# A change to a kernel

A Trainium2 kernel in raw Bass. Each change is traced through the code before it is run; then its result is given, and at the end why.

## The inputs

From the reference program:

~~~python
kernel_name = 'mk_macaron_d1_jaxref_r8_39ad1c'
~~~

The reference program's inputs, by name, type and shape:

~~~text
L0_attn_x: float32 [2, 1024, 128]
L0_attn_Wq: float32 [128, 128]
L0_attn_Wk: float32 [128, 128]
L0_attn_Wv: float32 [128, 128]
L0_attn_Wb: float32 [128, 4]
L0_attn_qc_w: float32 [128, 4]
L0_attn_kc_w: float32 [128, 4]
L0_attn_vc_w: float32 [128, 4]
L0_attn_fir_s: float32 [4, 32, 3]
L0_attn_fir_l: float32 [4, 32, 31]
L0_attn_gW1: float32 [640, 64]
L0_attn_gb1: float32 [64]
L0_attn_gW2: float32 [64, 4]
L0_attn_gb2: float32 [4]
L0_attn_temp: float32 [4]
L0_attn_eps_floor: float32 [4, 4]
L0_attn_onorm_w: float32 [32]
L0_attn_Wo: float32 [128, 128]
L0_ffn_gate_w: float32 [128, 8]
L0_ffn_gate_b: float32 [8]
L0_ffn_w1: float32 [8, 128, 512]
L0_ffn_b1: float32 [8, 512]
L0_ffn_w2: float32 [8, 512, 128]
L0_ffn_b2: float32 [8, 128]
~~~

## The kernel

This version passes the check below. Parts that the changes do not touch are left out, as marked.

~~~python
from contextlib import ExitStack
import concourse.bass as bass
from concourse import mybir
F32 = mybir.dt.float32
I32 = mybir.dt.int32
ALU = mybir.AluOpType
ACT = mybir.ActivationFunctionType
AX = mybir.AxisListType
P = 128
BANK = 512
LN_EPS = 1e-5
class Steps:
    def __init__(self, sem):
        self.sem, self.n = sem, 0
class Chain:
    def __init__(self, eng, steps):
        self.eng, self.steps, self.sem = eng, steps, steps.sem
# ... lines 18 to 24 left out
    def wait(self):
        self.eng.wait_ge(self.sem, self.n)
    def step(self, ins):
        self.link(ins)
        self.wait()
def moe_ffn(nc, rep, cst, mem, banks, NT, NE, F, lead=None):
    D = P
    FC = F // P
    MAXT = NT + NE - 1
# ... lines 34 to 48 stand in the diff
            return ctx.enter_context(nc.sbuf_tensor(f"{name}_{rep}", shape, dt))
        sems = []
# ... lines 51 to 57 stand in the diff
        rstd = sb("rstd", [P, NT])
        lg = sb("lg", [P, NT, NE])
        ex = sb("ex", [P, NT, NE])
        pb = sb("pb", [P, NT, NE])
# ... lines 62 to 64 left out
        first = sb("first", [P, NT])
        base = sb("base", [P, NC + 1, NE])
# ... lines 67 to 76 left out
        past = sb("past", [P, MAXT, NE])
        jump = sb("jump", [P, MAXT, NE])
        eoff = sb("eoff", [P, MAXT])
        etile = sb("etile", [P, MAXT], I32)
# ... lines 81 to 94 stand in the diff
        shifted, exp_done = sem("shifted"), sem("exp_done")
        onehot_ready = sem("onehot_ready")
        ranks_done, ranks_read = sem("ranks_done"), sem("ranks_read")
        pos_ready = sem("pos_ready")
# ... lines 99 to 105 stand in the diff
        h_psum, h_ready = sem("h_psum"), sem("h_ready")
# ... lines 107 to 126 stand in the diff
            for e in experts:
                r = eng.value_load(padrow[0:1, e:e + 1], min_val=0, max_val=NE * CAP - P)
                eng.dma_start(xsort[bass.ds(r, P), :], pad[:]).then_inc(pads_in, 16)
        with nc.Block() as block:
            @block.sync
# ... lines 132 to 138 stand in the diff
                    lead["store_pad"](sp, pad)
                store_pads(sp, range(0, NE, 2))
                sp.wait_ge(scattered, 16 * NT)
                sp.wait_ge(pads_in, 16 * NE)
# ... lines 143 to 149 stand in the diff
                if rep == 0:
                    lead["load_attn"](sp)
                sp.wait_ge(y_stored, 16 * MAXT)
                if not last:
                    xnext = mem["xnext"].rearrange("(t p) d -> p t d", p=P)
                    for c in range(NC):
                        sp.dma_start(X[:, tiles(c), :], xnext[:, tiles(c), :]).then_inc(mem["x_back"][c], 16)
# ... lines 157 to 163 stand in the diff
                gp.iota(base[:, 0, :], [[CAP, NE]], base=0, channel_multiplier=0, allow_small_or_imprecise_dtypes=True).then_inc(ranks_read, 1)
                if rep == 0:
                    gp.wait_ge(mem["numbered"], 1)
                for c in range(NC):
                    gp.wait_ge(pos_ready, c + 1)
                    for t in range(c * CT, (c + 1) * CT):
                        gp.indirect_dma_start(xsort, bass.IndirectOffsetOnAxis(pos[:, t:t + 1], 0),
                                              xr[:, t, :], None).then_inc(scattered, 16)
# ... lines 172 to 181 stand in the diff
                def turn(c):
                    for t in range(c * CT, (c + 1) * CT):
                        pe.wait_ge(xn_ready, t + 1)
                        if t % CT == 0 and c >= 2:
                            pe.wait_ge(xnT_ready, c - 1)
                        tr = pe.transpose(pT[c % 2][:, t % CT * P:(t % CT + 1) * P], xr[:, t, 0:D], ident[:])
                    tr.then_inc(xnT_psum, 1)
                def logits(c):
# ... lines 190 to 197 stand in the diff
                def ranks(c):
                    pe.wait_ge(onehot_ready, c + 1)
                    if c >= 2:
                        pe.wait_ge(ranks_read, c)
                    pe.matmul(pRank[c % 2][:, 0:CT * NE], before[:], onehot[:, tiles(c), :], start=True, stop=False, skip_group_check=True)
                    for k in range(CT):
                        mm = pe.matmul(pRank[c % 2][:, (k + 1) * NE:(CT + 1) * NE], ones[:],
                                       onehot[:, c * CT + k, :].unsqueeze(1).to_broadcast([P, CT - k, NE]),
# ... lines 206 to 309 stand in the diff
                def shift(c):
                    ve.wait_ge(gate_done, c + 1)
                    if c == 0 and rep == 0:
                        ve.wait_ge(mem["small_in"], 64)
                        ve.wait_ge(mem["consts"], 3)
                    ch.step(ve.tensor_tensor(lg[:, tiles(c), :], pGate[c % 2][:, 0:CT * NE].rearrange("p (t e) -> p t e", e=NE),
                                             gb[:].unsqueeze(1).to_broadcast([P, CT, NE]), ALU.add))
                    ch.step(ve.tensor_reduce(mx[:, tiles(c)], lg[:, tiles(c), :], AX.X, ALU.max))
                    ve.tensor_tensor(lg[:, tiles(c), :], lg[:, tiles(c), :], ebc(mx[:, tiles(c)]), ALU.subtract).then_inc(shifted, 1)
                def choose(c):
                    ve.wait_ge(exp_done, c + 1)
                    part = pb[:, tiles(c), :]
                    ch.step(ve.scalar_tensor_tensor(part, ex[:, tiles(c), :], 1.0, cst["falling"][:].unsqueeze(1).to_broadcast([P, CT, NE]),
                                                    ALU.is_ge, ALU.mult))
                    ch.step(ve.tensor_reduce(first[:, tiles(c)], part, AX.X, ALU.max))
                    ve.tensor_tensor(onehot[:, tiles(c), :], part, ebc(first[:, tiles(c)]), ALU.is_equal).then_inc(onehot_ready, 1)
                    ch.step(ve.tensor_reduce(den[:, tiles(c)], ex[:, tiles(c), :], AX.X, ALU.add))
                    ch.step(ve.reciprocal(den[:, tiles(c)], den[:, tiles(c)]))
                    ve.tensor_scalar(xr[:, tiles(c), D + 1], den[:, tiles(c)], 0.5, None, ALU.mult)
                def place(c):
                    ve.wait_ge(ranks_done, c + 1)
                    ve.wait_ge(ranks_read, c + 1)
                    ve.wait_ge(onehot_ready, c + 1)
                    part = slot[:, tiles(c), :]
                    ch.step(ve.tensor_tensor(part, pRank[c % 2][:, 0:CT * NE].rearrange("p (t e) -> p t e", e=NE),
                                             base[:, c, :].unsqueeze(1).to_broadcast([P, CT, NE]), ALU.add))
                    ve.tensor_tensor(base[:, c + 1, :], pRank[c % 2][:, CT * NE:(CT + 1) * NE], base[:, c, :], ALU.add).then_inc(ranks_read, 1)
# ... lines 337 to 356 stand in the diff
                ve.tensor_copy(padrow[:], base[:, NC, :]).then_inc(padrow_ready, 1)
                ch.step(ve.tensor_tensor(cnt[:], base[:, NC, :], base[:, 0, :], ALU.subtract))
                ch.step(ve.tensor_tensor(over[:], cnt[:].unsqueeze(2).to_broadcast([P, NE, NT]),
                                         cst["tilestart"][:, 0:NT].unsqueeze(1).to_broadcast([P, NE, NT]), ALU.is_gt))
# ... lines 361 to 366 left out
                ch.step(ve.tensor_reduce(row0f[:], jump[:], AX.X, ALU.add))
                ch.step(ve.tensor_tensor(row0f[:], row0f[:], cst["tilestart"][:], ALU.add))
                ch.step(ve.tensor_scalar(row0f[:], row0f[:], float(NE * CAP), None, ALU.min))
                ve.tensor_copy(row0[:], row0f[:]).then_inc(row0_ready, 1)
# ... lines 371 to 415 stand in the diff
def moments(ve, X, mem, ch, first, end, arrived=None):
    stats, mv = mem["stats"], mem["mv"]
    for n in range(first, end):
        if arrived is not None and n % 4 == 0:
            ve.wait_ge(arrived[n // 4], 16)
        bs = ve.bn_stats(stats[:, n, :], X[:, n, :])
    ch.step(bs)
    for n in range(first, end):
        ag = ve.bn_aggr(mv[:, n, :], stats[:, n, :])
    ch.step(ag)
def attn_project(nc, cst, mem, banks, B, L, NH, done):
    NT, NG, TB = B * L // P, B * L // BANK, 4
    DK = P // NH
    X, XN, XNT = mem["X"], mem["XN"], mem["XNT"]
    QT, KT, KBT, K, KB, V, VB, VP = (mem[n] for n in ("QT", "KT", "KBT", "K", "KB", "V", "VB", "VP"))
    ident = cst["ident"]
    TAPS, PAD, SHIFT = cst["convw"].shape[2], VP.shape[2] - L, 32
    with ExitStack() as ctx:
        def sb(name, shape, dt=F32):
            return ctx.enter_context(nc.sbuf_tensor(f"a_{name}", shape, dt))
        def sem(name):
            return ctx.enter_context(nc.semaphore(f"a_{name}"))
        vare, rstd = sb("vare", [P, NT]), sb("rstd", [P, NT])
# ... lines 439 to 448 left out
        var_ready, std_ready, xn_ready = sem("var_ready"), sem("std_ready"), sem("xn_ready")
# ... lines 450 to 466 left out
        with nc.Block() as block:
            @block.tensor
            def _(pe):
                for t in range(NT):
# ... lines 471 to 473 left out
                    tr = pe.transpose(banks[t // TB % 2][:, t % TB * P:(t % TB + 1) * P], XN[:, t, :], ident[:])
                    if t % TB == TB - 1:
                        tr.then_inc(xnT_psum, 1)
# ... lines 477 to 485 left out
                for t in range(NT):
                    mm = pe.matmul(banks[7][:, t * NH:(t + 1) * NH], XNT[:, t * P:(t + 1) * P], cst["wb"][:], start=True, stop=True)
                mm.then_inc(beta_psum, 1)
                def raw(w):
                    for g in range(NG):
# ... lines 491 to 493 left out
                        else:
                            pe.wait_ge((q_ready, k_ready)[w], g * BANK // L + 1)
                        if i >= 4:
                            pe.wait_ge(raw_taken, i - 3)
                        for t in range(TB):
# ... lines 499 to 504 left out
                            tr = pe.transpose(raw_ring[i % 4][:, t * P:(t + 1) * P], src, ident[:])
                        tr.then_inc(raw_psum, 1)
                for c in range(NG):
                    pe.wait_ge(proj_taken, NG + c + 1)
                    for k in range(TAPS - 1, -1, -1):
                        back = TAPS - 1 - k
                        skip = back if c * BANK % L == 0 else 0
                        mm = pe.matmul(ring[c][:, skip:], cst["wvk"][:, k, :], XNT[:, c * BANK + skip - back:(c + 1) * BANK - back],
# ... lines 513 to 521 left out
                for w, src in enumerate((Q, K, KB)):
                    pe.wait_ge(*((norm_ready, w + 1) if w < 2 else (kb_ready, 1)))
                    for g in range(NG):
# ... lines 525 to 527 left out
                        for t in range(TB):
                            tr = pe.transpose(ring[i % 4][:, t * P:(t + 1) * P], src[:, g * TB + t, :], ident[:])
# ... lines 530 to 565 left out
                def root(w):
                    act.wait_ge(ss_ready, w + 1)
                    act.activation(rn[:, w, :, :], ss[:, w, :, :], ACT.Sqrt).then_inc(rn_ready, 1)
# ... lines 569 to 595 left out
                ve.tensor_scalar(vare[:], mem["mv"][:, :, 1], LN_EPS, None, ALU.add).then_inc(var_ready, 1)
# ... lines 597 to 599 left out
                    ve.tensor_scalar(XN[:, n, :], X[:, n, :], mem["mv"][:, n, 0:1], rstd[:, n:n + 1],
                                     ALU.subtract, ALU.mult).then_inc(xn_ready, 1)
# ... lines 602 to 642 left out
    NT, TB, DK = B * L // P, 4, P // NH
    CT = P // C
# ... lines 645 to 656 left out
        def sb(name, shape, dt=F32):
            return ctx.enter_context(nc.sbuf_tensor(f"d_{name}", shape, dt))
        def sem(name):
            return ctx.enter_context(nc.semaphore(f"d_{name}"))
# ... lines 661 to 976 left out
                    ve.tensor_tensor(SB[:, b, :], banks[2 + b][:, 0:P], cst["blk"][:], ALU.mult).then_inc(s_ready, 1)
# ... lines 978 to 991 left out
    NT, NG, TB, DK = B * L // P, B * L // BANK, 4, P // NH
    NB, NP = 4, NH // 2
    X, XNT, V, VP, FS, FL, FLt, DEL = (mem[n] for n in ("X", "XNT", "V", "VP", "FS", "FL", "FLt", "DEL"))
    PAD = VP.shape[2] - L
    R = 2 * NB * NH
    ident = cst["ident"]
    with ExitStack() as ctx:
        def sb(name, shape, dt=F32):
            return ctx.enter_context(nc.sbuf_tensor(f"m_{name}", shape, dt))
        def sem(name):
            return ctx.enter_context(nc.semaphore(f"m_{name}"))
# ... lines 1003 to 1037 left out
        def tiles(c):
            return slice(c * TB, (c + 1) * TB)
# ... lines 1040 to 1094 left out
                def logits(c):
                    pe.wait_ge(gelu_ready, (c + 1) * NP)
                    if c >= 1:
                        pe.wait_ge(logit_read, c)
                    for t in range(TB):
                        for hp in range(NP):
                            o = t * NH * NB + hp * 2 * NB
                            mm = pe.matmul(banks[3][:, o:o + 2 * NB], G[:, c % 2, hp, t * P:(t + 1) * P], cst["w2bd"][:], start=True, stop=True)
                    mm.then_inc(logit_psum, 1)
# ... lines 1104 to 1152 left out
                def gelu(c):
                    if c >= 2:
                        act.wait_ge(logit_psum, c - 1)
                    for hp in range(NP):
                        i = c * NP + hp
                        act.wait_ge(gate_psum, i + 1)
                        act.activation(G[:, c % 2, hp, :], banks[4 + i % 4][:], ACT.Gelu, bias=cst["gb1"][:, 0:1]).then_inc(gelu_ready, 1)
                def exp(c):
                    act.wait_ge(shifted, c + 1)
                    act.activation(ex[:, tiles(c), :, :], lg[:, tiles(c), :, :], ACT.Exp).then_inc(exp_done, 1)
# ... lines 1163 to 1167 left out
                def root(c):
                    act.wait_ge(os_ready, c + 1)
                    act.activation(ro[:, tiles(c), :], os_[:, tiles(c), :], ACT.Sqrt).then_inc(ro_ready, 1)
# ... lines 1171 to 1244 left out
                def logits(c):
                    l = lg[:, tiles(c), :, :].rearrange("p t h b -> p (t h) b")
                    m = mx[:, tiles(c), :].rearrange("p t h -> p (t h)")
                    ve.wait_ge(logit_psum, c + 1)
                    ve.tensor_tensor(l, banks[3][:, 0:TB * NH * NB].rearrange("p (r b) -> p r b", b=NB),
                                     cst["gb2"][:].unsqueeze(1).to_broadcast(flat), ALU.add).then_inc(logit_read, 1)
                    ve.wait_ge(logit_read, c + 1)
                    ch.step(ve.tensor_tensor(lg[:, tiles(c), :, :], lg[:, tiles(c), :, :],
                                             cst["rtemp"][:].unsqueeze(1).unsqueeze(3).to_broadcast([P, TB, NH, NB]), ALU.mult))
                    ch.step(ve.tensor_reduce(m, l, AX.X, ALU.max))
                    ve.tensor_tensor(l, l, by_row(m), ALU.subtract).then_inc(shifted, 1)
# ... lines 1256 to 1310 left out
def attn_consts(nc, stack, cst, a, banks, NH, bias_ready):
    C, DK, NB, NP = 32, P // NH, 4, NH // 2
    HID = P
    U_ = a["L0_attn_gW1"].shape[1]
    def sb(name, shape, dt=F32):
        return stack.enter_context(nc.sbuf_tensor(f"c_{name}", shape, dt))
    def sem(name):
        return stack.enter_context(nc.semaphore(f"c_{name}"))
    wm, wr, wx = (sb(n, [P, NB, NP, P]) for n in ("wm", "wr", "wx"))
# ... lines 1320 to 1323 left out
    SPAN = cst["firT"].shape[2]
    firp = sb("firp", [P, SPAN])
    firt = sb("firt", [SPAN, P])
    slide = sb("slide", [SPAN, 5 * SPAN])
    fir_in, firp_psum, firp_taken = sem("fir_in"), sem("firp_psum"), sem("firp_taken")
    tap_psum, tap_taken = sem("tap_psum"), sem("tap_taken")
    wv_scaled, wv_taken = sem("wv_scaled"), sem("wv_taken")
    slide_ready = sem("slide_ready")
    zeroed, loaded, step, masks, ps = sem("zeroed"), sem("loaded"), sem("step"), sem("masks"), sem("ps")
    wbr = cst["wbr"]
    NLOAD = [0]
    def load(sp):
        def ld(dst, src):
            sp.dma_start(dst, src).then_inc(loaded, 16)
# ... lines 1338 to 1353 left out
        sp.wait_ge(zeroed, 6)
# ... lines 1355 to 1362 left out
    def make_masks(gp):
        n = [0]
        def sel_(dst, src, op, base, pattern, cm, last=False):
            gp.wait_ge(step, n[0])
            gp.affine_select(out=dst, in_=src, compare_op=op, fill=0.0, base=base, pattern=pattern,
                             channel_multiplier=cm).then_inc(step, 1)
# ... lines 1369 to 1398 left out
        gp.tensor_copy(full[:, 1, :], cst["ident"][:]).then_inc(masks, 1)
    def make_slide(gp):
        gp.memset(slide[:], 0.0).then_inc(slide_ready, 1)
        gp.wait_ge(slide_ready, 1)
        for k in (1, 3):
            cp = gp.tensor_copy(slide[:, k * SPAN + 1:(k + 1) * SPAN + 1], cst["ident"][0:SPAN, 0:SPAN])
        cp.then_inc(slide_ready, 1)
    def clear_taps(gp):
        gp.memset(firp[:], 0.0).then_inc(zeroed, 1)
# ... lines 1408 to 1430 stand in the diff
    def zero(gp):
        for z in (wm, wr, wx, wbr, cst["w2bd"]):
            gp.memset(z[:], 0.0).then_inc(zeroed, 1)
    def finish(ve):
        ch = Chain(ve, cst["dve_steps"])
# ... lines 1436 to 1442 stand in the diff
        ve.reciprocal(cst["rtemp"][:], cst["rtemp"][:])
        ve.tensor_scalar(cst["floor"][:], cst["floor"][:], 1e-7, 0.1, ALU.max, ALU.min)
        ve.tensor_scalar(cst["wo"][:], cst["wo"][:], onrep[:, 0:1], None, ALU.mult)
# ... lines 1446 to 1454 stand in the diff
            w = (wr, wx)[i // NB]
            mm = pe.matmul(banks[0][0:8 * NH, 0:NP * P], sel[:, i, :, :].rearrange("p b h -> p (b h)"),
                           w[:, i % NB, :, :].rearrange("p n u -> p (n u)"), start=(i == 0), stop=(i == 7))
        mm.then_inc(ps, 1)
        pe.wait_ge(wv_scaled, 1)
# ... lines 1460 to 1465 stand in the diff
            sc = act.activation(wvs[:, k, :], banks[1][:, 0:P], ACT.Copy, scale=cst["convw"][:, 2, k:k + 1])
        sc.then_inc(wv_scaled, 1)
        act.wait_ge(ps, 3)
# ... lines 1469 to 1474 stand in the diff
    B, L, D = x.shape
    NT = B * L // P
    NE, _, F = a["L0_ffn_w1"].shape
    FC = F // P
    MAXT = NT + NE - 1
    NH = a["L0_attn_Wb"].shape[1]
    with ExitStack() as ctx:
        def sb(name, shape, dt=F32):
            return ctx.enter_context(nc.sbuf_tensor(name, shape, dt))
        def sem(name):
            return ctx.enter_context(nc.semaphore(name))
        banks = [ctx.enter_context(nc.psum_tensor(f"bank{i}", [P, BANK], F32)) for i in range(8)]
        WIDE, CAP = 2 * D + 2, NT * P + P
        xr = sb("xr", [P, NT, WIDE])
        X = xr[:, :, D + 2:WIDE]
        XN = xr[:, :, 0:D]
        XNT = sb("XNT", [P, NT * P])
        b1T = sb("b1T", [P, NE, FC])
        b2bc = sb("b2bc", [P, NE, D])
        cst = {
            "dve_steps": Steps(sem("dve_step")),
            "ident": sb("ident", [P, P]), "before": sb("before", [P, P]), "ones": sb("ones", [P, P]),
            "gw": sb("gw", [P, NE]), "gb": sb("gb", [P, NE]),
            "falling": sb("falling", [P, NE]), "tilestart": sb("tilestart", [P, MAXT]), "tileno": sb("tileno", [P, MAXT]),
            "blk": sb("blk", [P, P]), "mmask": sb("mmask", [P, P]),
# ... lines 1500 to 1507 left out
        xnext = nc.dram_tensor("xnext", (NT * P, D), F32, kind="Internal").ap()
        ST, ms = sb("ST", [P, NT, 2, 4, NH]), sb("ms", [P, NT, 4, NH])
        mem = {"ST": ST, "ms": ms, "stats": sb("stats", [P, NT, 6]), "mv": sb("mv", [P, NT, 2]), "X": X, "xr": xr, "XN": XN, "XNT": XNT, "b1T": b1T, "b2bc": b2bc, "a": a,
               "xsort": xsort, "xnext": xnext}
        small_in, pool_step, consts, bias_psum = (sem(n) for n in ("small_in", "pool_step", "consts", "bias_psum"))
        x_in, x_back = ([sem(f"{n}{c}") for c in range(4)] for n in ("x_in", "x_back"))
        pad_stored = sem("pad_stored")
        mem["pad_stored"], mem["numbered"], mem["bias_ready"] = pad_stored, sem("numbered"), sem("bias_ready")
        start = ctx.enter_context(ExitStack())
        b2rows = start.enter_context(nc.sbuf_tensor("b2rows", [NE, D], F32))
        b1rows = start.enter_context(nc.sbuf_tensor("b1rows", [NE * FC, P], F32))
        load, zero, make_masks, make_slide, products, take_products, finish, clear_taps, load_taps, taps, take_taps = \
# ... lines 1520 to 1522 left out
        def load_x(sp):
            for c in range(4):
                sp.dma_start(X[:, 4 * c:4 * c + 4, :], x.rearrange("b (n p) d -> p (b n) d", p=P)[:, 4 * c:4 * c + 4, :]).then_inc(x_in[c], 16)
        def store_pad(sp, pad):
            sp.dma_start(xsort[NE * CAP:NE * CAP + P, :], pad[:]).then_inc(pad_stored, 16)
        def lead_scalar(act):
            act.dma_start(cst["gw"][:], a["L0_ffn_gate_w"]).then_inc(small_in, 16)
            act.dma_start(cst["gb"][:], a["L0_ffn_gate_b"].partition_broadcast(P)).then_inc(small_in, 16)
# ... lines 1531 to 1541 stand in the diff
            gp.memset(cst["ones"][:], 1.0).then_inc(pool_step, 1)
            gp.iota(cst["falling"][:], [[-1, NE]], base=NE, channel_multiplier=0, allow_small_or_imprecise_dtypes=True)
            gp.iota(cst["tilestart"][:], [[P, MAXT]], base=0, channel_multiplier=0, allow_small_or_imprecise_dtypes=True)
            gp.iota(cst["tileno"][:], [[1, MAXT]], base=0, channel_multiplier=0, allow_small_or_imprecise_dtypes=True).then_inc(consts, 1)
            gp.wait_ge(pool_step, 2)
            gp.affine_select(out=cst["ident"][:], in_=cst["ident"][:], compare_op=ALU.not_equal, fill=1.0,
# ... lines 1548 to 1566 stand in the diff
        with ExitStack() as attn:
            PAD = 32
            def ab(name, shape):
                mem[name] = attn.enter_context(nc.sbuf_tensor(name, shape, F32))
# ... lines 1571 to 1575 left out
            with ExitStack() as delta:
                def db(name, shape):
                    mem[name] = delta.enter_context(nc.sbuf_tensor(name, shape, F32))
# ... lines 1579 to 1604 left out
~~~

## The check

Each version is built for the chip and then run in the instruction-level simulator with its race detector on. The run must end, and the outputs must be finite and agree with the reference within bounds. A version can fail by a data race, a semaphore race, a deadlock, NaN or inf, wrong values, a read of memory that it has not written, or a refusal by the build. The simulator fills memory that was never written with NaN and refuses most reads of bytes that still belong to an earlier tile. The race detector takes semaphore waits and drains, with what follows from them, as order. Queue order serves between TensorE's matmuls and transposes, except in the row-tile case below; on another engine it does not order a compute instruction's write after an earlier compute instruction's read, whatever the distance. It also counts as data races, when nothing orders them, two engines on one PSUM bank and 32-partition quadrant, reads included; two matmuls from different row tiles of one tiling mode into one bank and quadrant; and two Pool instructions in which different Q7 cores both read or both write the same 16 partitions, the cores being counted from each operand's start partition. A wait on an engine's compute instruction covers its earlier compute instructions. Most reads of SBUF or PSUM bytes last written under another tensor's name are refused, padding included.

## Change 1, to the kernel above

~~~diff
--- before.py
+++ after.py
@@ -34,15 +34,13 @@
     CAP = NT * P + P
     CT = 4
     NC = NT // CT
-    groups = [(g, min(4, MAXT - g)) for g in range(0, MAXT, 4)]
+    LOADS = [(g, min(2, MAXT - g)) for g in range(0, MAXT, 2)]
     X, xr, b1T, b2bc, a = mem["X"], mem["xr"], mem["b1T"], mem["b2bc"], mem["a"]
     XNT = mem["XNT"]
     xsort = mem["xsort"]
     last = rep == 1
     WIDE = 2 * D + 2
     NB = 4
-    FIRST = 2
-    HEAD = MAXT % NB + NB
     ident, before, ones, gw, gb = cst["ident"], cst["before"], cst["ones"], cst["gw"], cst["gb"]
     with ExitStack() as ctx:
         def sb(name, shape, dt=F32):
@@ -51,7 +49,7 @@
         def sem(name):
             sems.append(nc.alloc_semaphore(name=f"{name}_{rep}"))
             return sems[-1]
-        W1 = sb("W1", [P, NE, F])
+        W1 = sb("W1", [P, NE, F + FC])
         W2 = sb("W2", [P, NE, FC, D])
         weights_in = sem("weights_in")
         vare = sb("vare", [P, NT])
@@ -81,14 +79,12 @@
         row0f = sb("row0f", [P, MAXT])
         row0 = sb("row0", [P, MAXT], I32)
         xs = sb("xs", [P, MAXT, WIDE])
-        row = sb("row", [P, MAXT], I32)
         pad = sb("pad", [P, WIDE])
         xT = sb("xT", [P, MAXT, P])
-        b1s = sb("b1s", [P, NB, FC])
-        w1s = sb("w1s", [P, NB, F])
+        w1s = sb("w1s", [P, NB, F + FC])
         hT = sb("hT", [P, 2, FC, P])
         Y = sb("Y", [P, MAXT, D])
-        var_ready, std_ready = sem("var_ready"), sem("std_ready")
+        var_ready, std_ready, b1_ready = sem("var_ready"), sem("std_ready"), sem("b1_ready")
         xn_ready = sem("xn_ready")
         xnT_psum, xnT_ready = sem("xnT_psum"), sem("xnT_ready")
         gate_done = sem("gate_done")
@@ -99,7 +95,7 @@
         padrow_ready, pads_in = sem("padrow_ready"), sem("pads_in")
         row0_ready, etile_ready = sem("row0_ready"), sem("etile_ready")
         scattered, pad_made = sem("scattered"), sem("pad_made")
-        x_loaded = [sem(f"x_loaded{c}") for c in range(len(groups))]
+        x_loaded = [sem(f"x_loaded{c}") for c in range(len(LOADS))]
         xT_psum, xT_ready = sem("xT_psum"), sem("xT_ready")
         staged = sem("staged")
         base_ready = sem("base_ready")
@@ -107,20 +103,11 @@
         y_psum, y_ready, y_stored = sem("y_psum"), sem("y_ready"), sem("y_stored")
         pT, pGate, pRank = banks[0:2], (banks[2], banks[5]), banks[3:5]
         pX, pH, pY = banks[0:2], banks[2:4], banks[4:6]
+        mv = mem["mv"]
         def tiles(c):
             return slice(c * CT, (c + 1) * CT)
-        def each_tile(eng, body):
-            for t in range(HEAD):
-                body(t, t % NB)
-            with eng.Fori(HEAD, MAXT - 2 * NB + 1, NB) as i:
-                for k in range(NB):
-                    body(i + k, (HEAD + k) % NB)
-            for t in range(MAXT - NB, MAXT):
-                body(t, t % NB)
-        def before_tile(t, n):
-            return isinstance(t, int) and t < n
-        def exists(t):
-            return not isinstance(t, int) or t < MAXT
+        def row(t):
+            return xs[:, t, D:D + 1].bitcast(I32)
         def store_pads(eng, experts):
             eng.wait_ge(pad_made, 1)
             eng.wait_ge(padrow_ready, 1)
@@ -132,7 +119,7 @@
             def _(sp):
                 if rep == 0:
                     lead["load_x"](sp)
-                sp.dma_start(W1[:], a["L0_ffn_w1"].rearrange("e d f -> d e f")).then_inc(weights_in, 16)
+                sp.dma_start(W1[:, :, 0:F], a["L0_ffn_w1"].rearrange("e d f -> d e f")).then_inc(weights_in, 16)
                 sp.dma_start(W2[:], a["L0_ffn_w2"].rearrange("e (j f) d -> f e j d", f=P)).then_inc(weights_in, 16)
                 if rep == 0:
                     sp.wait_ge(pad_made, 1)
@@ -143,7 +130,7 @@
                 sp.wait_ge(row0_ready, 1)
                 if rep == 0:
                     sp.wait_ge(mem["pad_stored"], 16)
-                for c, (g, n) in enumerate(groups):
+                for c, (g, n) in enumerate(LOADS):
                     for t in range(g, g + n):
                         r = sp.value_load(row0[0:1, t:t + 1], min_val=0, max_val=NE * CAP)
                         sp.dma_start(xs[:, t, :], xsort[bass.ds(r, P), :]).then_inc(x_loaded[c], 16)
@@ -157,7 +144,7 @@
             @block.gpsimd
             def _(gp):
                 gp.memset(pad[:, 0:D], 0.0)
-                gp.memset(pad[:, D:D + 1], float(NT * P))
+                gp.memset(pad[:, D:D + 1].bitcast(I32), NT * P)
                 gp.memset(pad[:, D + 1:WIDE], 0.0).then_inc(pad_made, 1)
                 if rep == 0:
                     lead["gpsimd"](gp)
@@ -172,10 +159,8 @@
                 if rep == 0:
                     lead["make_masks"](gp)
                 for t in range(MAXT):
-                    if t % 4 == 0:
-                        gp.wait_ge(xT_ready, t // 4 + 1)
                     gp.wait_ge(y_ready, t + 1)
-                    gp.indirect_dma_start(mem["out"] if last else mem["xnext"], bass.IndirectOffsetOnAxis(row[:, t:t + 1], 0), Y[:, t, :], None,
+                    gp.indirect_dma_start(mem["out"] if last else mem["xnext"], bass.IndirectOffsetOnAxis(row(t), 0), Y[:, t, :], None,
                                           bounds_check=NT * P - 1, oob_is_err=False).then_inc(y_stored, 16)
             @block.tensor
             def _(pe):
@@ -190,8 +175,6 @@
                     pe.wait_ge(xnT_ready, c + 1)
                     if c >= 2:
                         pe.wait_ge(shifted, c - 1)
-                    if c == 1 and rep == 0:
-                        pe.wait_ge(mem["bias_ready"], 2)
                     for t in range(c * CT, (c + 1) * CT):
                         mm = pe.matmul(pGate[c % 2][:, t % CT * NE:(t % CT + 1) * NE], XNT[:, t * P:(t + 1) * P], gw[:], start=True, stop=True)
                     mm.then_inc(gate_done, 1)
@@ -206,104 +189,121 @@
                                        start=False, stop=(k == CT - 1), skip_group_check=True)
                     mm.then_inc(ranks_done, 1)
                 if rep == 0:
-                    lead["turn_bias"](pe)
+                    pe.wait_ge(mem["consts"], 3)
+                    pe.wait_ge(mem["small_in"], 64)
                 turn(0)
+                logits(0)
                 turn(1)
-                logits(0)
+                ranks(0)
+                logits(1)
                 turn(2)
-                logits(1)
-                ranks(0)
+                ranks(1)
+                logits(2)
                 turn(3)
-                logits(2)
-                ranks(1)
+                ranks(2)
                 logits(3)
-                ranks(2)
                 ranks(3)
                 if rep == 0:
-                    lead["taps"](pe)
+                    lead["turn_bias"](pe)
+                    lead["taps"](pe, 0, 3)
                 pe.wait_ge(etile_ready, 1)
                 pe.wait_ge(weights_in, 32)
-                def sorted_group(c):
-                    g, n = groups[c]
-                    pe.wait_ge(x_loaded[c], 16 * n)
-                    if c >= 2:
-                        pe.wait_ge(xT_ready, c - 1)
-                    for t in range(n):
-                        tr = pe.transpose(pX[c % 2][:, t * P:(t + 1) * P], xs[:, g + t, 0:D], ident[:])
-                    tr.then_inc(xT_psum, 1)
-                def up(t, s):
-                    if isinstance(t, int):
-                        pe.wait_ge(xT_ready, min(t // 4 + 1, len(groups)) if t < HEAD else len(groups))
-                    if not before_tile(t, 2):
-                        pe.wait_ge(h_ready, FC * t - FC)
+                def turn_rows(t):
+                    pe.wait_ge(x_loaded[t // 2], 16 * LOADS[t // 2][1])
+                    if t >= 2:
+                        pe.wait_ge(xT_ready, t - 1)
+                    pe.transpose(pX[t % 2][:, 0:P], xs[:, t, 0:D], ident[:]).then_inc(xT_psum, 1)
+                def up(t):
+                    pe.wait_ge(xT_ready, t + 1)
+                    if t >= 2:
+                        pe.wait_ge(h_ready, FC * (t - 1))
                     pe.wait_ge(staged, t + 1)
                     for j in range(FC):
-                        mm = pe.matmul(pH[s % 2][:, j * P:(j + 1) * P], w1s[:, s, j * P:(j + 1) * P],
-                                       xT[:, bass.ds(t, 1), :], start=True, stop=True)
+                        mm = pe.matmul(pH[t % 2][:, j * P:(j + 1) * P], w1s[:, t % NB, j * P:(j + 1) * P], xT[:, t, :], start=True, stop=True)
                     mm.then_inc(h_psum, 1)
-                def tile_products(t, s):
-                    if isinstance(t, int) and FIRST + t < len(groups):
-                        sorted_group(FIRST + t)
-                    if exists(t + 1):
-                        up(t + 1, (s + 1) % NB)
-                    e = pe.value_load(etile[0:1, bass.ds(t, 1)], min_val=0, max_val=NE - 1)
-                    pe.wait_ge(h_ready, FC * t + FC)
-                    if not before_tile(t, 2):
+                def down(t):
+                    e = pe.value_load(etile[0:1, t:t + 1], min_val=0, max_val=NE - 1)
+                    pe.wait_ge(h_ready, FC * (t + 1))
+                    if t >= 2:
                         pe.wait_ge(y_ready, t - 1)
                     for j in range(FC):
-                        mm = pe.matmul(pY[s % 2][:, 0:D], hT[:, s % 2, j, :], W2[:, bass.ds(e, 1), j, :],
+                        mm = pe.matmul(pY[t % 2][:, 0:D], hT[:, t % 2, j, :], W2[:, bass.ds(e, 1), j, :],
                                        start=(j == 0), stop=(j == FC - 1))
                     mm.then_inc(y_psum, 1)
-                for c in range(FIRST):
-                    sorted_group(c)
-                up(0, 0)
-                each_tile(pe, tile_products)
+                turn_rows(0)
+                turn_rows(1)
+                up(0)
+                for t in range(MAXT):
+                    if t + 2 < MAXT:
+                        turn_rows(t + 2)
+                    if t + 1 < MAXT:
+                        up(t + 1)
+                    down(t)
                 if rep == 0:
                     lead["products"](pe)
             @block.scalar
             def _(act):
                 if rep == 0:
                     lead["scalar"](act)
-                act.wait_ge(var_ready, 1)
-                act.activation(rstd[:], vare[:], ACT.Sqrt).then_inc(std_ready, 1)
+                def root(c):
+                    act.wait_ge(var_ready, c + 1)
+                    act.activation(rstd[:, tiles(c)], vare[:, tiles(c)], ACT.Sqrt).then_inc(std_ready, 1)
                 def copy_turned(c):
                     act.wait_ge(xnT_psum, c + 1)
                     act.activation(XNT[:, c * BANK:(c + 1) * BANK], pT[c % 2][:], ACT.Copy).then_inc(xnT_ready, 1)
                 def exp(c):
                     act.wait_ge(shifted, c + 1)
                     act.activation(ex[:, tiles(c), :], lg[:, tiles(c), :], ACT.Exp).then_inc(exp_done, 1)
+                root(0)
                 copy_turned(0)
+                root(1)
+                exp(0)
                 copy_turned(1)
-                exp(0)
+                root(2)
+                exp(1)
                 copy_turned(2)
-                exp(1)
+                root(3)
+                exp(2)
                 copy_turned(3)
-                exp(2)
                 exp(3)
                 store_pads(act, range(1, NE, 2))
                 if rep == 0:
-                    lead["take_taps"](act)
-                def gelu(t, s):
+                    lead["take_bias"](act)
+                act.wait_ge(mem["bias_ready"], 3)
+                act.activation(W1[:, :, F:F + FC], b1T[:], ACT.Copy).then_inc(b1_ready, 1)
+                if rep == 0:
+                    lead["take_taps"](act, 0, 3)
+                def copy_rows(t):
+                    act.wait_ge(xT_psum, t + 1)
+                    act.activation(xT[:, t, :], pX[t % 2][:, 0:P], ACT.Copy).then_inc(xT_ready, 1)
+                def gelu(t):
                     act.wait_ge(h_psum, t + 1)
-                    if not before_tile(t, 2):
+                    if t >= 2:
                         act.wait_ge(y_psum, t - 1)
                     for j in range(FC):
-                        act.activation(hT[:, s % 2, j, :], pH[s % 2][:, j * P:(j + 1) * P], ACT.Gelu,
-                                       bias=b1s[:, s, j:j + 1]).then_inc(h_ready, 1)
-                each_tile(act, gelu)
+                        act.activation(hT[:, t % 2, j, :], pH[t % 2][:, j * P:(j + 1) * P], ACT.Gelu,
+                                       bias=w1s[:, t % NB, F + j:F + j + 1]).then_inc(h_ready, 1)
+                copy_rows(0)
+                copy_rows(1)
+                for t in range(MAXT):
+                    gelu(t)
+                    if t + 2 < MAXT:
+                        copy_rows(t + 2)
                 if rep == 0:
                     lead["take_products"](act)
             @block.vector
             def _(ve):
                 ch = Chain(ve, cst["dve_steps"])
-                moments(ve, X, mem, ch, 0 if rep == 0 else NT - 4, NT, mem["x_in"] if rep == 0 else None)
-                ve.tensor_scalar(vare[:], mem["mv"][:, :, 1], LN_EPS, None, ALU.add).then_inc(var_ready, 1)
                 ve.memset(zero[:], 0.0)
-                ve.wait_ge(std_ready, 1)
-                ch.step(ve.reciprocal(rstd[:], rstd[:]))
+                def variance(c):
+                    if rep == 0 or c == NC - 1:
+                        moments(ve, X, mem, ch, c * CT, (c + 1) * CT, mem["x_in"] if rep == 0 else None)
+                    ve.tensor_scalar(vare[:, tiles(c)], mv[:, tiles(c), 1], LN_EPS, None, ALU.add).then_inc(var_ready, 1)
                 def normalise(c):
+                    ve.wait_ge(std_ready, c + 1)
+                    ch.step(ve.reciprocal(rstd[:, tiles(c)], rstd[:, tiles(c)]))
                     for t in range(c * CT, (c + 1) * CT):
-                        ve.tensor_scalar(xr[:, t, 0:D], X[:, t, :], mem["mv"][:, t, 0:1], rstd[:, t:t + 1],
+                        ve.tensor_scalar(xr[:, t, 0:D], X[:, t, :], mv[:, t, 0:1], rstd[:, t:t + 1],
                                          ALU.subtract, ALU.mult).then_inc(xn_ready, 1)
                 def ebc(ap):
                     return ap.unsqueeze(2).to_broadcast([P, CT, NE])
@@ -337,20 +337,24 @@
                     ch.step(ve.tensor_tensor(part, part, onehot[:, tiles(c), :], ALU.mult))
                     ch.step(ve.tensor_reduce(posf[:, tiles(c)], part, AX.X, ALU.add))
                     ve.tensor_copy(pos[:, tiles(c)], posf[:, tiles(c)]).then_inc(pos_ready, 1)
+                variance(0)
                 normalise(0)
+                variance(1)
+                shift(0)
                 normalise(1)
-                shift(0)
+                choose(0)
+                variance(2)
+                place(0)
+                shift(1)
                 normalise(2)
-                choose(0)
-                shift(1)
+                choose(1)
+                variance(3)
+                place(1)
+                shift(2)
                 normalise(3)
-                place(0)
-                choose(1)
-                shift(2)
-                place(1)
                 choose(2)
+                place(2)
                 shift(3)
-                place(2)
                 choose(3)
                 place(3)
                 ve.wait_ge(ranks_read, NC + 1)
@@ -371,45 +375,38 @@
                 ch.step(ve.tensor_reduce(eoff[:], past[:], AX.X, ALU.add))
                 ch.step(ve.tensor_scalar(eoff[:], eoff[:], float(NE - 1), None, ALU.min))
                 ve.tensor_copy(etile[:], eoff[:]).then_inc(etile_ready, 1)
-                def stage(t, s):
-                    e = ve.value_load(etile[0:1, bass.ds(t, 1)], min_val=0, max_val=NE - 1)
-                    if not before_tile(t, NB):
+                experts = {}
+                def stage(t):
+                    experts[t] = ve.value_load(etile[0:1, t:t + 1], min_val=0, max_val=NE - 1)
+                    if t >= NB:
                         ve.wait_ge(h_psum, t - NB + 1)
-                        ve.wait_ge(h_ready, FC * t - FC * (NB - 1))
-                    ve.tensor_copy(b1s[:, s, :], b1T[:, bass.ds(e, 1), :])
-                    ve.tensor_copy(w1s[:, s, :], W1[:, bass.ds(e, 1), :]).then_inc(staged, 1)
+                        ve.wait_ge(h_ready, FC * (t - NB + 1))
+                    ve.tensor_copy(w1s[:, t % NB, :], W1[:, bass.ds(experts[t], 1), :]).then_inc(staged, 1)
                 def base_rows(t):
-                    e = ve.value_load(etile[0:1, bass.ds(t, 1)], min_val=0, max_val=NE - 1)
-                    ve.scalar_tensor_tensor(xs[:, bass.ds(t, 1), D + 2:WIDE], b2bc[:, bass.ds(e, 1), :], xs[:, bass.ds(t, 1), D + 1:D + 2],
-                                            xs[:, bass.ds(t, 1), D + 2:WIDE], ALU.mult, ALU.add).then_inc(base_ready, 1)
-                def take_y(t, s):
+                    ve.wait_ge(x_loaded[t // 2], 16 * LOADS[t // 2][1])
+                    ve.scalar_tensor_tensor(xs[:, t, D + 2:WIDE], b2bc[:, bass.ds(experts[t], 1), :], xs[:, t, D + 1:D + 2],
+                                            xs[:, t, D + 2:WIDE], ALU.mult, ALU.add).then_inc(base_ready, 1)
+                def take_y(t):
                     ve.wait_ge(y_psum, t + 1)
                     ve.wait_ge(base_ready, t + 1)
-                    ve.scalar_tensor_tensor(Y[:, bass.ds(t, 1), :], pY[s % 2][:, 0:D], xs[:, bass.ds(t, 1), D + 1:D + 2],
-                                            xs[:, bass.ds(t, 1), D + 2:WIDE], ALU.mult, ALU.add).then_inc(y_ready, 1)
-                def take_group(c):
-                    g, n = groups[c]
-                    ve.wait_ge(xT_psum, c + 1)
-                    ve.tensor_copy(row[:, g:g + n], xs[:, g:g + n, D])
-                    ve.tensor_copy(xT[:, g:g + n, :], pX[c % 2][:, 0:n * P].rearrange("p (t q) -> p t q", q=P)).then_inc(xT_ready, 1)
-                def around(t, s):
-                    if isinstance(t, int) and FIRST + t < len(groups):
-                        take_group(FIRST + t)
-                    if exists(t + NB - 1):
-                        stage(t + NB - 1, (s + NB - 1) % NB)
-                    base_rows(t)
-                    if not before_tile(t, 1):
-                        take_y(t - 1, (s + NB - 1) % NB)
+                    ve.scalar_tensor_tensor(Y[:, t, :], pY[t % 2][:, 0:D], xs[:, t, D + 1:D + 2],
+                                            xs[:, t, D + 2:WIDE], ALU.mult, ALU.add).then_inc(y_ready, 1)
                 ve.wait_ge(etile_ready, 1)
                 ve.wait_ge(weights_in, 32)
+                ve.wait_ge(b1_ready, 1)
                 if rep == 0:
                     ve.wait_ge(mem["bias_ready"], 3)
                 for t in range(NB - 1):
-                    stage(t, t)
-                for c in range(FIRST):
-                    take_group(c)
-                each_tile(ve, around)
-                take_y(MAXT - 1, (MAXT - 1) % NB)
+                    stage(t)
+                base_rows(0)
+                for t in range(MAXT):
+                    if t + NB - 1 < MAXT:
+                        stage(t + NB - 1)
+                    if t + 1 < MAXT:
+                        base_rows(t + 1)
+                    if t > 0:
+                        take_y(t - 1)
+                take_y(MAXT - 1)
                 if rep == 0:
                     lead["finish"](ve)
         return sems
@@ -1408,23 +1405,25 @@
     def load_taps(act):
         act.wait_ge(zeroed, 1)
         act.dma_start(firp[:, 0:a["L0_attn_fir_l"].shape[2]], a["L0_attn_fir_l"].rearrange("h d k -> (h d) k")).then_inc(fir_in, 16)
-    def taps(pe):
+    def taps(pe, first, end):
         pe.wait_ge(bias_ready, 3)
-        pe.wait_ge(slide_ready, 2)
-        pe.wait_ge(fir_in, 16)
-        pe.transpose(banks[6][0:SPAN, 0:P], firp[:], cst["ident"][:]).then_inc(firp_psum, 1)
-        pe.wait_ge(firp_taken, 1)
-        for q in range(SPAN // 4):
+        if first == 0:
+            pe.wait_ge(slide_ready, 2)
+            pe.wait_ge(fir_in, 16)
+            pe.transpose(banks[6][0:SPAN, 0:P], firp[:], cst["ident"][:]).then_inc(firp_psum, 1)
+            pe.wait_ge(firp_taken, 1)
+        for q in range(first, end):
             if q >= 2:
                 pe.wait_ge(tap_taken, q - 1)
             for k in range(4):
                 t = 4 * q + k
                 mm = pe.matmul(banks[6 + q % 2][:, k * P:(k + 1) * P], slide[:, SPAN - 1 - t:5 * SPAN - 1 - t], firt[:], start=True, stop=True)
             mm.then_inc(tap_psum, 1)
-    def take_taps(act):
-        act.wait_ge(firp_psum, 1)
-        act.activation(firt[:], banks[6][0:SPAN, 0:P], ACT.Copy).then_inc(firp_taken, 1)
-        for q in range(SPAN // 4):
+    def take_taps(act, first, end):
+        if first == 0:
+            act.wait_ge(firp_psum, 1)
+            act.activation(firt[:], banks[6][0:SPAN, 0:P], ACT.Copy).then_inc(firp_taken, 1)
+        for q in range(first, end):
             act.wait_ge(tap_psum, q + 1)
             act.activation(cst["firT"][:, :, 4 * q:4 * q + 4].rearrange("p c t -> p t c"), banks[6 + q % 2][:].rearrange("p (t c) -> p t c", c=P),
                            ACT.Copy).then_inc(tap_taken, 1)
@@ -1436,7 +1435,7 @@
         ve.wait_ge(ps, 1)
         for i in range(2):
             w = wbr[:].rearrange("p b n u -> p (b n u)")[:, i * BANK:(i + 1) * BANK]
-            ve.scalar_tensor_tensor(w, banks[6 + i][:], 1.0 / DK, w, ALU.mult, ALU.add)
+            ve.scalar_tensor_tensor(w, banks[2 + i][:], 1.0 / DK, w, ALU.mult, ALU.add)
         for i, dst in enumerate((cst["t2mask"], cst["istack"])):
             ve.tensor_reduce(dst[:], full[:, i, :].rearrange("p (b c) -> p c b", c=C), AX.X, ALU.add)
         ch.step(ve.tensor_scalar(cst["rtemp"][:], cst["rtemp"][:], 0.2, 10.0, ALU.max, ALU.min))
@@ -1446,9 +1445,8 @@
     def products(pe):
         pe.wait_ge(masks, 1)
         pe.wait_ge(loaded, NLOAD[0])
-        pe.wait_ge(tap_taken, SPAN // 4)
         for i in range(2):
-            mm = pe.matmul(banks[6 + i][:], cst["blk"][:], wm[:].rearrange("p b n u -> p (b n u)")[:, i * BANK:(i + 1) * BANK], start=True, stop=True)
+            mm = pe.matmul(banks[2 + i][:], cst["blk"][:], wm[:].rearrange("p b n u -> p (b n u)")[:, i * BANK:(i + 1) * BANK], start=True, stop=True)
         mm.then_inc(ps, 1)
         pe.transpose(banks[1][:, 0:P], cst["wqkv"][:, 2, :], cst["ident"][:]).then_inc(ps, 1)
         for i in range(8):
@@ -1460,6 +1458,7 @@
         for k in range(4):
             tr = pe.transpose(banks[1][:, k * P:(k + 1) * P], wvs[:, k, :], cst["ident"][:])
         tr.then_inc(ps, 1)
+        taps(pe, 3, SPAN // 4)
     def take_products(act):
         act.wait_ge(ps, 2)
         for k in range(4):
@@ -1469,6 +1468,7 @@
         act.activation(cst["wst"][:].rearrange("p n u -> p (n u)"), banks[0][0:8 * NH, 0:NP * P], ACT.Copy)
         act.wait_ge(ps, 4)
         act.activation(cst["wvk"][:].rearrange("p k c -> p (k c)"), banks[1][:], ACT.Copy)
+        take_taps(act, 3, SPAN // 4)
     return load, zero, make_masks, make_slide, products, take_products, finish, clear_taps, load_taps, taps, take_taps
 def program(nc, a):
     x, out = a["L0_attn_x"], a["out"]
@@ -1531,11 +1531,12 @@
             act.dma_start(b1rows[:], a["L0_ffn_b1"].rearrange("e (j f) -> (e j) f", f=P)).then_inc(small_in, 16)
             act.dma_start(b2rows[:], a["L0_ffn_b2"]).then_inc(small_in, 16)
             load_taps(act)
+        def take_bias(act):
             act.wait_ge(bias_psum, 1)
-            act.activation(b1T[:].rearrange("p e j -> p (e j)"), banks[7][:, 0:NE * FC], ACT.Copy).then_inc(mem["bias_ready"], 1)
+            act.activation(b1T[:].rearrange("p e j -> p (e j)"), banks[2][:, 0:NE * FC], ACT.Copy).then_inc(mem["bias_ready"], 1)
             act.wait_ge(bias_psum, 2)
             for k in range(2):
-                act.activation(b2bc[:, 4 * k:4 * k + 4, :], banks[5 + k][:].rearrange("p (e d) -> p e d", d=D), ACT.Copy).then_inc(mem["bias_ready"], 1)
+                act.activation(b2bc[:, 4 * k:4 * k + 4, :], banks[6 + k][:].rearrange("p (e d) -> p e d", d=D), ACT.Copy).then_inc(mem["bias_ready"], 1)
         def lead_gpsimd(gp):
             gp.memset(cst["ident"][:], 0.0).then_inc(pool_step, 1)
             clear_taps(gp)
@@ -1548,19 +1549,17 @@
                              base=0, pattern=[[-1, P]], channel_multiplier=1).then_inc(consts, 1)
             gp.affine_select(out=cst["before"][:], in_=cst["ones"][:], compare_op=ALU.is_gt, fill=0.0,
                              base=0, pattern=[[1, P]], channel_multiplier=-1).then_inc(consts, 1)
-            gp.iota(xr[:, :, D], [[P, NT]], base=0, channel_multiplier=1, allow_small_or_imprecise_dtypes=True).then_inc(mem["numbered"], 1)
+            gp.iota(xr[:, :, D].bitcast(I32), [[P, NT]], base=0, channel_multiplier=1).then_inc(mem["numbered"], 1)
             gp.wait_ge(consts, 3)
             make_slide(gp)
             zero(gp)
         def turn_bias(pe):
-            pe.wait_ge(consts, 3)
-            pe.wait_ge(small_in, 64)
-            pe.transpose(banks[7][:, 0:NE * FC], b1rows[:], cst["ident"][0:NE * FC, 0:NE * FC]).then_inc(bias_psum, 1)
+            pe.transpose(banks[2][:, 0:NE * FC], b1rows[:], cst["ident"][0:NE * FC, 0:NE * FC]).then_inc(bias_psum, 1)
             for e in range(NE):
-                mm = pe.matmul(banks[5 + e // 4][:, e % 4 * D:(e % 4 + 1) * D], cst["ident"][0:NE, e:e + 1].to_broadcast([NE, P]), b2rows[:],
+                mm = pe.matmul(banks[6 + e // 4][:, e % 4 * D:(e % 4 + 1) * D], cst["ident"][0:NE, e:e + 1].to_broadcast([NE, P]), b2rows[:],
                                start=True, stop=True)
             mm.then_inc(bias_psum, 1)
-        lead = {"load_x": load_x, "store_pad": store_pad, "load_attn": load, "scalar": lead_scalar, "gpsimd": lead_gpsimd, "turn_bias": turn_bias,
+        lead = {"load_x": load_x, "store_pad": store_pad, "load_attn": load, "scalar": lead_scalar, "take_bias": take_bias, "gpsimd": lead_gpsimd, "turn_bias": turn_bias,
                 "make_masks": make_masks, "taps": taps, "take_taps": take_taps, "products": products, "take_products": take_products, "finish": finish}
         done = moe_ffn(nc, 0, cst, mem, banks, NT, NE, F, lead)
         start.close()
~~~

### Trace

1. The diff in order.
- `groups` becomes `LOADS` (pairs). `FIRST`, `HEAD`, `each_tile`, `before_tile` and `exists` go, so the `Fori` loops are unrolled.
- `W1` and `w1s` gain FC columns. `b1s` and `row` go, and semaphore `b1_ready` is added.
- Column D of `pad`, `xr` and `xs` holds int32 bits. `row(t)` is a bitcast view used as scatter offset.
- PE order is changed. `turn_bias` moves after `ranks(3)`, onto banks 2, 6, 7.
- The row turn becomes per tile, and its copy moves from DVE to ACT.
- Variance, root and normalise are split by c.
- `taps` is split at q = 3, and `products` moves from banks 6, 7 to 2, 3.

2. Sizes: NC = 4 from the four `x_in` semaphores, so NT = 16. `b2bc` is filled in two halves of four experts, so NE = 8 and MAXT = 23. `LOADS` has 12 entries, the last being (22, 1). For t = 22, `x_loaded[11]` is waited to 16*1. For t = 0..21 the wait is 32, which is both DMAs in full. No partial count is relied on.

3. Does the new front order deadlock?
- DVE `variance(0)` gives var_ready 1, ACT `root(0)` std_ready 1, `normalise(0)` xn_ready 4, PE `turn(0)`, ACT `copy_turned(0)`, PE `logits(0)` gate_done 1.
- DVE does `variance(1)` (ACT `root(1)`) and `shift(0)` (ACT `exp(0)`). Then `normalise(1)` gives xn_ready 8, PE `turn(1)`, ACT `copy_turned(1)`.
- `choose(0)` gives onehot_ready 1, PE `ranks(0)`. DVE `variance(2)` then `place(0)`. PE `logits(1)` needs xnT_ready 2, which is met.
- Middle trip: `shift(1)`, `normalise(2)` on std_ready 3 from `root(2)`, PE `turn(2)`, `choose(1)` on `exp(1)`, PE `ranks(1)`, `variance(3)`, `place(1)`.
- End: `shift(2)`, ACT `exp(2)`, `normalise(3)` on `root(3)`, `turn(3)`, `choose(2)`, `ranks(2)` with ranks_read at least 2, `place(2)`, `logits(3)`, `shift(3)`, `choose(3)`, `ranks(3)`, `place(3)`.
- Every wait is met by an earlier entry.

4. Front banks. `turn(2)` rewrites bank 0 after xnT_ready 1. `logits(2)` rewrites bank 2 after shifted 1. `ranks(2)` rewrites bank 3 after ranks_read 2, counted after `place(0)` has read it. The dropped bias wait in `logits(1)` guarded bank 5, which bias no longer uses. `gw` and `ident` are covered by PE's new waits, `consts` 3 and `small_in` 64.

5. Does `turn_bias` on bank 2 meet a DVE read by `shift(2)`? `ranks(3)` waited `onehot_ready` 4, which follows `shift(3)` on DVE, so that read is finished. ACT's read in `take_bias` comes before bias_ready 1. `up(0)` rewrites bank 2 only after `staged` 1, and stage is behind `ve.wait_ge(b1_ready, 1)`. Banks 6 and 7 are reused by `taps` only after `bias_ready` 3.

6. ACT waits in `store_pads` for `padrow_ready`, from DVE after `place(3)`. That needs `ranks(3)`, which precedes `turn_bias` on PE. `taps(pe, 0, 3)` waits `bias_ready` 3, which ACT gives before `take_taps`. No cycle forms.

7. Bias columns. SP writes `W1[:, :, 0:F]`; ACT writes `W1[:, :, F:F + FC]`; the bytes are disjoint. `stage` reads both after `weights_in` 32 and `b1_ready` 1. In rep 1 `bias_ready` still stands at 3 unless an unprinted line clears it; its semaphore is not in the returned `sems`. Net SBUF growth is small: with FC = 4, about 128 + 64 bytes in, 64 + 92 out.

8. Main loop, first trips.
- PE: `turn_rows(0)`, `turn_rows(1)`, `up(0)` (xT_ready 1, staged 1), `turn_rows(2)` (xT_ready 1), `up(1)`, `down(0)` (h_ready FC).
- ACT: `copy_rows(0)`, `copy_rows(1)`, `gelu(0)`, `copy_rows(2)`.
- PE t = 1: `turn_rows(3)` needs xT_ready 2; `up(2)` needs xT_ready 3, given after `gelu(0)`, and h_ready FC.
- ACT `gelu(2)` needs y_psum 1 from `down(0)`. DVE `stage(4)` needs h_psum 1 and h_ready FC.
- Middle, t = 10: `up(11)` needs staged 12, from DVE iteration 8, which sits after `take_y(6)`; `down(6)` is long past.
- Last: `down(22)` needs y_ready 21, so `take_y(20)`, in DVE iteration 21.
- All are reachable.

9. Slot reuse. `w1s[:, t % NB, :]` is rewritten after `up(t-4)` and all FC gelus of t-4, which covers the bias read too. `hT` is rewritten after y_psum t-1. Bank pH is rewritten after h_ready FC*(t-1), pX after xT_ready t-1, and pY after y_ready t-1. Each names the exact last user. The gelu bias read is ordered after staging through `h_psum`, since PE waited on `staged`.

10. `base_rows` now waits `x_loaded` itself, replacing the order that came from `take_group`. It writes columns D+2 onward, while PE reads 0:D. `experts[t]` outlives at most two or three later loads; whether the builder keeps 23 live registers is not printed.

11. Does the scatter read its offsets before they land? GpSimd waits `y_ready` t+1; `take_y` waited `base_ready`, and `base_rows` waited `x_loaded`. So the removed `xT_ready` wait was redundant. Same-dtype DMAs carry the integer bits, and the pad value 2048 exceeds `bounds_check` 2047. No printed arithmetic touches column D of `xs`. The int32 offset is a [P, 1] view as before, and GpSimd's writes stay in SBUF.

12. In rep 1, `variance(0)` reads `mv` tiles 0..3 without a preceding `ch.step` in this block. They were written before a block boundary; the writing lines are left out. Later normalises are behind `std_ready`, after this block's DVE work. `variance(3)` does `moments(12, 16)` before its read.

13. Taps and products. q = 3 writes bank 7 after tap_taken 2, the take of q = 1. Products' banks 2 and 3 were last read by `gelu(22)` and `gelu(21)`, both covered by `down(22)`'s h_ready wait. Banks 0 and 1 were last read by `copy_rows`, covered by the xT_ready waits. `finish` reads banks 2 and 3 after ps 1, and nothing printed rewrites them afterwards in this block. PE ends with `taps`, ACT with `take_taps`, in matching order.

14. Semaphores: `x_loaded` doubles to 12 per rep plus `b1_ready`. The Trainium skill gives 256 per core; the total here cannot be formed from the printed lines.

15. No fault follows from the printed lines. The riskiest new access is bank 2 shared by bias, up and products, closed by `ve.wait_ge(b1_ready, 1)` before staging and by `down`'s h_ready wait. Residual risk is in the bitcast views, live registers and rep 1's `mv` read. The forecast is a pass.

Verdict before the run: it passes the check (chance of passing: 82 in 100).

### Result

The version passed the check. It also gave the right result on a Trainium2 chip.

## Why change 1 passed

A near version failed with a data race:

~~~text
RaceCondition: Single-core race (core 0)
READ(b1T) without proper synchronization with prior op WRITE(b1T) which is Activation instruction #6, but this READ is only synchronized with Activation instructions through #0.
Prior Instruction I-1999 : ACT Activation wait:S[bias_psum]>=1 out=[dt.float32@b1T_set:[[32, 128], [1, 32]]] in=[dt.float32@bank7_set:[[512, 128], [1, 32]], 0, 1, 0] func=ActivationFunctionType.Copy  update:S[bias_ready]++1
Current Instruction I-2003 : ACT Activation out=[dt.float32@W1_0_set+512:[[4128, 128], [516, 8], [1, 4]]] in=[dt.float32@b1T_set:[[32, 128], [1, 32]], 0, 1, 0] func=ActivationFunctionType.Copy  update:S[b1_ready_0]++1
~~~

From that version to this one (the hunks that bear on the fault; 6 others are left out):

~~~diff
--- before.py
+++ after.py
@@ -246,5 +246,4 @@
                 if rep == 0:
                     lead["scalar"](act)
-                act.activation(W1[:, :, F:F + FC], b1T[:], ACT.Copy).then_inc(b1_ready, 1)
                 def root(c):
                     act.wait_ge(var_ready, c + 1)
@@ -270,5 +269,9 @@
                 store_pads(act, range(1, NE, 2))
                 if rep == 0:
-                    lead["take_taps"](act, 0, 5)
+                    lead["take_bias"](act)
+                act.wait_ge(mem["bias_ready"], 3)
+                act.activation(W1[:, :, F:F + FC], b1T[:], ACT.Copy).then_inc(b1_ready, 1)
+                if rep == 0:
+                    lead["take_taps"](act, 0, 3)
                 def copy_rows(t):
                     act.wait_ge(xT_psum, t + 1)
@@ -1529,9 +1532,10 @@
             act.dma_start(b2rows[:], a["L0_ffn_b2"]).then_inc(small_in, 16)
             load_taps(act)
+        def take_bias(act):
             act.wait_ge(bias_psum, 1)
-            act.activation(b1T[:].rearrange("p e j -> p (e j)"), banks[7][:, 0:NE * FC], ACT.Copy).then_inc(mem["bias_ready"], 1)
+            act.activation(b1T[:].rearrange("p e j -> p (e j)"), banks[2][:, 0:NE * FC], ACT.Copy).then_inc(mem["bias_ready"], 1)
             act.wait_ge(bias_psum, 2)
             for k in range(2):
-                act.activation(b2bc[:, 4 * k:4 * k + 4, :], banks[5 + k][:].rearrange("p (e d) -> p e d", d=D), ACT.Copy).then_inc(mem["bias_ready"], 1)
+                act.activation(b2bc[:, 4 * k:4 * k + 4, :], banks[6 + k][:].rearrange("p (e d) -> p e d", d=D), ACT.Copy).then_inc(mem["bias_ready"], 1)
         def lead_gpsimd(gp):
             gp.memset(cst["ident"][:], 0.0).then_inc(pool_step, 1)
~~~

The place most easily broken is ScalarE reading back its own `b1T`. `take_bias` writes it with `act.activation(b1T[:].rearrange(...), banks[2][:, 0:NE * FC], ACT.Copy).then_inc(mem["bias_ready"], 1)`, and the same engine soon copies it into `W1[:, :, F:F + FC]`. What orders the pair is `act.wait_ge(mem["bias_ready"], 3)`. The semaphore rises once for `b1T` and twice for `b2bc`, so 3 requires the `b1T` write.

In the near version the `W1` copy followed `lead["scalar"](act)`, which held the bias copies, with no `bias_ready` wait between. Its message names this pair: I-1999 writes `b1T` and raises `bias_ready`; I-2003 reads it into `W1_0`, synchronised "only ... through #0" although the write is Activation #6. The two `b2bc` copies between them gave no order.

The deciding rule comes from the message and the check: on ScalarE, issue order does not order a read after a write. The Trainium skill agrees in kind: its Vector engine page measured a stale read of a ScalarE accumulator output used as the next op's `scale` operand. In that measurement one intervening DVE op removed the stale read; the race detector gives no such credit. The near version on the chip: not run.

From there the bytes reach DVE by `ve.wait_ge(b1_ready, 1)`. The other moves, on banks 2, 6 and 7, are held as traced, by `onehot_ready`, `bias_ready`, `b1_ready`, `tap_taken` and `h_ready`.

The trace in hindsight. Steps 3, 5, 8, 9 and 13 decided it, and their counts recount correctly. The gap is in step 7: it checked the `W1` bias columns only from `stage`, by `weights_in` 32 and `b1_ready` 1, and mentioned `bias_ready` 3 only for rep 1. It never asked what orders the ScalarE copy after the ScalarE write of `b1T` in rep 0, the place where the near version failed; step 15 named bank 2 instead. Steps 7, 10, 12 and 14 rested partly on what is not printed. The pass settles, for this build, the int32 views, the registers behind `experts`, the semaphore total and the rep 1 read of `mv`.

To carry over. When a change adds an instruction that reads what the same ScalarE queue wrote a few instructions earlier, look for a wait and count that its value requires that write, or for an explicit drain between the two; for this check neither queue order nor compute instructions in between will do.
